# Attention pipeline re-staged to four groups in flight, with a three-slot logit area in PSUM and new instruction orders on the tensor, vector and scalar engines

A Trainium2 kernel in raw Bass, reviewed for correctness before it was run.

## The reference

~~~python
import numpy as np
import jax
import jax.numpy as jnp
def _softmax(x, axis=-1):
    return jax.nn.softmax(x, axis=axis)
def _gelu(x):
    return jax.nn.gelu(x, approximate=True)
def _silu(x):
    return jax.nn.silu(x)
def _sigmoid(x):
    return jax.nn.sigmoid(x)
def _layernorm(x, axis=-1, eps=1e-05):
    m = jnp.mean(x, axis=axis, keepdims=True)
    v = jnp.var(x, axis=axis, keepdims=True)
    return (x - m) / jnp.sqrt(v + eps)
def _scatter_add(tgt, idx, src, axis=0):
    return tgt.at[idx].add(src)
def _segment_sum(src, seg, n):
    return jax.ops.segment_sum(src, seg, n)
kernel_name = 'mk_gnn_resnorm_d2_gnn_r8_95a7a4'
def setup_inputs(seed: int=0):
    np.random.seed(seed)
    _w = jnp.asarray
    def _rec_inputs():
        import jax
        import jax.numpy as jnp
        _gk = jax.random.key(seed)
        x = -0.0003713 + 1 * jax.random.normal(jax.random.fold_in(_gk, 1), (12500, 128), jnp.float32)
        _s = jax.random.randint(jax.random.fold_in(_gk, 2), (200000,), 0, 12500, jnp.int32)
        _d = jax.random.randint(jax.random.fold_in(_gk, 3), (200000,), 0, 12500, jnp.int32)
        _loop = jnp.arange(12500, dtype=jnp.int32)
        src = jnp.concatenate([_s, _d, _loop])
        dst = jnp.concatenate([_d, _s, _loop])
        _o = jnp.argsort(dst, stable=True)
        src = src[_o]
        dst = dst[_o]
        edge_attr_64 = -7.08334e-05 + 0.999895 * jax.random.normal(jax.random.fold_in(_gk, 12), (412500, 64), jnp.float32)
        edge_weight = jax.random.uniform(jax.random.fold_in(_gk, 14), (412500,), jnp.float32, 0.0, 1)
        return (x, src, dst, edge_attr_64, edge_weight)
    x, src, dst, edge_attr_64, edge_weight = _rec_inputs()
    def _L0_gnn_setup():
        import jax, jax.numpy as jnp
        import numpy as np
        N_NODES = 12500
        N_EDGES = 200000
        EMB = 128
        key = jax.random.key(seed)
        k1, k2, k3, k4, k5, k6 = jax.random.split(key, 6)
        embeddings = jax.random.normal(k1, (N_NODES, EMB), dtype=jnp.float32)
        edge_row = jax.random.randint(k2, (N_EDGES,), 0, N_NODES, dtype=jnp.int32)
        edge_col = jax.random.randint(k3, (N_EDGES,), 0, N_NODES, dtype=jnp.int32)
        edge_val = jax.random.uniform(k4, (N_EDGES,), dtype=jnp.float32)
        W1 = jax.random.normal(k5, (EMB, EMB), dtype=jnp.float32) * (1.0 / np.sqrt(EMB))
        W2 = jax.random.normal(k6, (EMB, EMB), dtype=jnp.float32) * (1.0 / np.sqrt(EMB))
        return {'embeddings': embeddings, 'edge_row': edge_row, 'edge_col': edge_col, 'edge_val': edge_val, 'W1': W1, 'W2': W2}
    _L0_gnn_all = _L0_gnn_setup()
    _L0_gnn_in = {k: v for k, v in _L0_gnn_all.items() if k in ('W1', 'W2')}
    del _L0_gnn_all
    def _L1_gnn_setup():
        import jax, jax.numpy as jnp
        import numpy as np
        N, E, D, H, ED = (6250, 75000, 128, 8, 64)
        DH = D // H
        SCALE = DH ** (-0.5)
        key = jax.random.key(seed)
        ks = jax.random.split(key, 12)
        s = 1.0 / np.sqrt(D)
        se = 1.0 / np.sqrt(ED)
        return {'x': jax.random.normal(ks[0], (N, D), jnp.float32), 'edge_attr': jax.random.normal(ks[1], (E, ED), jnp.float32), 'Wq': jax.random.uniform(ks[2], (D, D), jnp.float32, -s, s), 'bq': jnp.zeros((D,), jnp.float32), 'Wk': jax.random.uniform(ks[3], (D, D), jnp.float32, -s, s), 'bk': jnp.zeros((D,), jnp.float32), 'Wv': jax.random.uniform(ks[4], (D, D), jnp.float32, -s, s), 'bv': jnp.zeros((D,), jnp.float32), 'We': jax.random.uniform(ks[5], (ED, D), jnp.float32, -se, se), 'be': jnp.zeros((D,), jnp.float32), 'Wo': jax.random.uniform(ks[6], (D, D), jnp.float32, -s, s), 'bo': jnp.zeros((D,), jnp.float32), 'edge_index': jax.random.randint(ks[7], (2, E), 0, N, jnp.int32)}
    _L1_gnn_all = _L1_gnn_setup()
    _L1_gnn_in = {k: v for k, v in _L1_gnn_all.items() if k in ('Wq', 'bq', 'Wk', 'bk', 'Wv', 'bv', 'We', 'be', 'Wo', 'bo')}
    del _L1_gnn_all
    return {'x': x, 'src': src, 'dst': dst, 'edge_attr_64': edge_attr_64, 'edge_weight': edge_weight, 'L0_gnn_W1': _L0_gnn_in['W1'], 'L0_gnn_W2': _L0_gnn_in['W2'], 'L1_gnn_Wq': _L1_gnn_in['Wq'], 'L1_gnn_bq': _L1_gnn_in['bq'], 'L1_gnn_Wk': _L1_gnn_in['Wk'], 'L1_gnn_bk': _L1_gnn_in['bk'], 'L1_gnn_Wv': _L1_gnn_in['Wv'], 'L1_gnn_bv': _L1_gnn_in['bv'], 'L1_gnn_We': _L1_gnn_in['We'], 'L1_gnn_be': _L1_gnn_in['be'], 'L1_gnn_Wo': _L1_gnn_in['Wo'], 'L1_gnn_bo': _L1_gnn_in['bo']}
def reference(x, src, dst, edge_attr_64, edge_weight, L0_gnn_W1, L0_gnn_W2, L1_gnn_Wq, L1_gnn_bq, L1_gnn_Wk, L1_gnn_bk, L1_gnn_Wv, L1_gnn_bv, L1_gnn_We, L1_gnn_be, L1_gnn_Wo, L1_gnn_bo):
    import jax
    import jax.numpy as jnp
    def _L0_gnn_ref(embeddings, edge_row, edge_col, edge_val, W1, W2):
        import jax, jax.numpy as jnp
        import numpy as np
        N_NODES = 12500
        N_EDGES = 200000
        EMB = 128
        gathered = embeddings[edge_col] * edge_val[:, None]
        relevant = jax.ops.segment_sum(gathered, edge_row, num_segments=N_NODES)
        non_interactive = relevant @ W1
        interactive = relevant * embeddings @ W2
        return non_interactive + interactive
    def _L1_gnn_ref(x, edge_attr, Wq, bq, Wk, bk, Wv, bv, We, be, Wo, bo, edge_index):
        import jax, jax.numpy as jnp
        import numpy as np
        N, E, D, H, ED = (6250, 75000, 128, 8, 64)
        DH = D // H
        SCALE = DH ** (-0.5)
        src, dst = (edge_index[0], edge_index[1])
        n = x.shape[0]
        q = (x @ Wq + bq).reshape(n, H, DH)
        k = (x @ Wk + bk).reshape(n, H, DH)
        v = (x @ Wv + bv).reshape(n, H, DH)
        e = (edge_attr @ We + be).reshape(-1, H, DH)
        q_dst = q[dst]
        k_src = k[src]
        logits = ((q_dst * k_src).sum(-1) + (q_dst * e).sum(-1)) * SCALE
        m = jax.ops.segment_max(logits, dst, num_segments=n)
        ex = jnp.exp(logits - m[dst])
        denom = jax.ops.segment_sum(ex, dst, num_segments=n)
        attn = ex / denom[dst]
        messages = attn[..., None] * v[src]
        out = jax.ops.segment_sum(messages, dst, num_segments=n)
        out = out.reshape(n, D)
        return out @ Wo + bo
    edge_index = jnp.stack([src, dst])
    x = _layernorm(x + _L0_gnn_ref(x, src, dst, edge_weight, L0_gnn_W1, L0_gnn_W2), axis=-1)
    x = _layernorm(x + _L1_gnn_ref(x, edge_attr_64, L1_gnn_Wq, L1_gnn_bq, L1_gnn_Wk, L1_gnn_bk, L1_gnn_Wv, L1_gnn_bv, L1_gnn_We, L1_gnn_be, L1_gnn_Wo, L1_gnn_bo, edge_index), axis=-1)
    return x
_drawn_inputs = setup_inputs
def setup_inputs(seed=0):
    import zlib
    import numpy as np
    out = dict(_drawn_inputs(seed))
    spreads = {'L1_gnn_bq': (0.0, 0.8),
     'L1_gnn_bk': (0.0, 0.8),
     'L1_gnn_bv': (0.0, 0.1),
     'L1_gnn_be': (0.0, 0.8),
     'L1_gnn_bo': (0.0, 0.1)}
    factors = {'edge_attr_64': 2.721, 'L1_gnn_We': 2.712}
    for name, (base, spread) in spreads.items():
        noise = np.random.default_rng([zlib.crc32(name.encode()), seed]).standard_normal(out[name].shape)
        drawn = base * np.exp(spread * noise) if base else spread * noise
        out[name] = jnp.asarray(drawn.astype(out[name].dtype))
    for name, factor in factors.items():
        out[name] = (out[name] * factor).astype(out[name].dtype)
    return out
~~~

## The kernel before

This version passed the check below.

Parts that the change does not touch are left out, as marked.

~~~python
from contextlib import ExitStack
import concourse.bass as bass
from concourse import mybir
F32 = mybir.dt.float32
I32 = mybir.dt.int32
BF16 = mybir.dt.bfloat16
ALU = mybir.AluOpType
ACT = mybir.ActivationFunctionType
AX_X = mybir.AxisListType.X
P = 128
G = 8
REPLICAS = 4
BIG = 1.0e30
EPS = 1.0e-5
NB = 4 * P
FAR = 180.0
TO_128 = 1.5 * 2.0 ** 30
def load_starts(eng, regs, words, top):
    eng.load(regs, words)
    return [eng.snap(r, min_val=0, max_val=top) for r in regs]
class Step:
    def __init__(self, u, k, unroll):
# ... lines 23 to 51 left out
def build_gnn(nc, x, src, dst, edge_attr, edge_weight, W1, W2, Wq, bq, Wk, bk, Wv, bv, We, be, Wo, bo, out):
    N, D = x.shape
    E, ED = edge_attr.shape
    H = 8
    DH = D // H
    SCALE = float(DH) ** -0.5
    assert D == P and ED == 64 and N >= NB
    NG = -(-E // (G * P))
    T = NG * G
    NC = -(-T // P)
    TP = NC * P
    PAD_DST = N + P
    FULL_ROWS = E // P
    TAIL = E - FULL_ROWS * P
    LAST = N - P
    GP = G * P
    dst_pad = nc.dram_tensor("dst_pad", (1 + TP * P + 1,), I32).ap()
    src_flat = nc.dram_tensor("src_flat", (TP * P,), F32).ap()
    rel_flat = nc.dram_tensor("rel_flat", (TP * P,), BF16).ap()
    marks = nc.dram_tensor("marks", (TP, 4, P), F32).ap()
    whole = nc.dram_tensor("whole", (2, TP), F32).ap()
    src_cols = nc.dram_tensor("src_cols", (P, TP), I32).ap()
    neg_cols = nc.dram_tensor("neg_cols", (P, TP), F32).ap()
    starts = nc.dram_tensor("starts", (TP,), I32).ap()
    firsts = nc.dram_tensor("firsts", (TP,), I32).ap()
    rel_sum = [nc.dram_tensor(f"rel_sum{r}", (N + P, D), F32).ap() for r in range(REPLICAS)]
    x1_rows = nc.dram_tensor("x1_rows", (N, D), F32).ap()
    q_rows = nc.dram_tensor("q_rows", (N, D), F32).ap()
    kv_rows = nc.dram_tensor("kv_rows", (N, 2 * D), F32).ap()
    with ExitStack() as outer:
        passed = outer.enter_context(nc.semaphore("passed"))
        def keep(name, shape, dt=F32):
            return outer.enter_context(nc.sbuf_tensor(name, shape, dt))
# ... lines 85 to 87 left out
        with ExitStack() as mid:
            def sb(name, shape, dt=F32):
                return mid.enter_context(nc.sbuf_tensor(name, shape, dt))
# ... lines 91 to 101 left out
def prepare(nc, e):
    N, E, NC, TP = e["N"], e["E"], e["NC"], e["TP"]
    FULL_ROWS, TAIL, PAD_DST, LAST = e["FULL_ROWS"], e["TAIL"], e["PAD_DST"], e["LAST"]
# ... lines 105 to 110 left out
    FC = FULL_ROWS // P
    FR = FULL_ROWS - FC * P
    ZC = 7
    ZW = (N + P) // ZC
    assert ZW * ZC == N + P
    with ExitStack() as ctx:
        def sb(name, shape, dt=F32):
            return ctx.enter_context(nc.sbuf_tensor(name, shape, dt))
        def sem(name):
            return ctx.enter_context(nc.semaphore(name))
# ... lines 121 to 133 left out
        psum = [ctx.enter_context(nc.psum_tensor(f"turn{i}", [P, 512], F32)) for i in range(2)]
# ... lines 135 to 260 left out
def neighbours(nc, e):
    N, D, NG, T, GP, LAST = e["N"], e["D"], e["NG"], e["T"], e["GP"], e["LAST"]
# ... lines 263 to 265 left out
    with ExitStack() as ctx:
        def sb(name, shape, dt=F32):
            return ctx.enter_context(nc.sbuf_tensor(name, shape, dt))
        def sem(name):
            return ctx.enter_context(nc.semaphore(name))
# ... lines 271 to 282 left out
        coef_ps = [ctx.enter_context(nc.psum_tensor(f"coef_ps{i}", [P, 4, P], F32)) for i in range(2)]
        sum_ps = [ctx.enter_context(nc.psum_tensor(f"sum_ps{i}", [P, 4, P], F32)) for i in range(2)]
# ... lines 285 to 288 left out
        PER = G // REPLICAS
# ... lines 290 to 423 left out
def nodes_one(nc, e):
    N, D = e["N"], e["D"]
# ... lines 426 to 428 left out
    NK = N // NB + 1
    BLOCKS = 4
    TAIL = (NK - BLOCKS) % BLOCKS + BLOCKS
    with ExitStack() as ctx:
        def sb(name, shape, dt=F32):
            return ctx.enter_context(nc.sbuf_tensor(name, shape, dt))
        def ps(name):
            return ctx.enter_context(nc.psum_tensor(name, [P, 4, P], F32))
        def sem(name):
            return ctx.enter_context(nc.semaphore("n1_" + name))
# ... lines 439 to 462 left out
        CH = 4 + 4 + 1
        def nodes_of(s):
            return bass.ds(s.g * NB if s.before(NK - 1) else N - NB, NB)
        with nc.Block() as block:
# ... lines 467 to 526 left out
            def _(pe):
# ... lines 528 to 543 left out
                def turn_x1(s):
                    pe.wait_ge(x1_ready, s.g * 4 + 4)
                    for j in range(4):
                        mm = nc.tensor.transpose(x1_ps[:, j, :], x1[:, s.turn(2), j, :], ident[:])
                    mm.then_inc(x1_turned, 1)
                def through_qkv(s):
                    pe.wait_ge(x1_out, s.g + 1)
# ... lines 551 to 600 left out
PERIOD = (("q", 1, 2), ("q", 1, 3), ("attr", 2, 0), ("q", 2, 0), ("q", 2, 1), ("attr", 2, 1))
GROUPS = 3
class Group:
    def __init__(self, u, k, counts=None, landed=None):
        self.u, self.k, self.counts, self.bytes = u, k, counts, landed
    def plus(self, d):
        return Group(self.u, self.k + d, self.counts, self.bytes)
    @property
    def g(self):
        return self.u * GROUPS + self.k
    def is_from(self, n):
        return self.counts is not None or self.k >= n
    def is_under(self, n):
        return self.counts is not None or self.k < n
    @property
    def slot(self):
        return self.k % GROUPS
    def count(self, per=1, less=0):
        done = per * (self.k + 1) - less
        return done if self.counts is None else self.counts[per, done]
    def landed(self, per):
        turn = self.k // GROUPS + 1
        return per * turn if self.bytes is None else self.bytes[per, turn]
def groups(eng, n, head, tail, counts, landed, body):
    assert head % GROUPS == 0 and (n - head - tail) % GROUPS == 0
    for k in range(head):
# ... lines 627 to 641 left out
def attention_and_out(nc, e):
    N, D, H = e["N"], e["D"], e["H"]
    with ExitStack() as ctx:
        def sb(name, shape, dt=F32):
            return ctx.enter_context(nc.sbuf_tensor(name, shape, dt))
# ... lines 647 to 650 left out
def attention(nc, e, acc, den_lane):
    N, D, H, DH, ED = e["N"], e["D"], e["H"], e["DH"], e["ED"]
    LAST, E, SCALE = e["LAST"], e["E"], e["SCALE"]
# ... lines 654 to 658 left out
    A, B, U, S = 16, 4, 8, 4
    NG = -(-E // (A * P))
    UP, AP = U * P, A * P
    LAST_ROW = (NG - 1) * AP
    LONG = (E - LAST_ROW) // P
    SHORT = E - LAST_ROW - LONG * P
    assert S < LONG < U and 0 < SHORT and NG * A <= e["TP"]
    HEAD = GROUPS
    TAIL = (NG - HEAD - 3) % GROUPS + 3
    Q = 32
    def has(g):
        return g.is_from(0) and g.is_under(NG)
    with ExitStack() as ctx:
        def sb(name, shape, dt=F32):
            return ctx.enter_context(nc.sbuf_tensor(name, shape, dt))
        def sem(name):
            return ctx.enter_context(nc.semaphore("at_" + name))
# ... lines 676 to 706 left out
        decay = sb("decay", [P, 2])
        below = sb("below", [P, P])
        weight = sb("weight", [P, 3, P])
        msg = sb("msg", [P, 2, S, D])
        ke_ps = [ctx.enter_context(nc.psum_tensor(f"ke_ps{i}", [P, S, P], F32)) for i in range(2)]
        ring_ps = [ctx.enter_context(nc.psum_tensor(f"ring_ps{i}", [P, S, P], F32)) for i in range(2)]
        out_ps = ctx.enter_context(nc.psum_tensor("out_ps", [P, 2, S, P], F32))
        logit_bank = ctx.enter_context(nc.psum_tensor("logit_ps", [P, 512], F32))
        misc = ctx.enter_context(nc.psum_tensor("misc_ps", [P, 512], F32))
        logit_ps = logit_bank[:, 0:P]
        weight_ps = misc[:, 0:P]
        ends_ps = misc[0:H, P:P + 2 * A]
        flow_ps = misc[:, P + 64:P + 64 + 2 * (A + 1)]
        drop_ps = misc[:, P + 128:P + 130]
        setup_in, c_a, c_b, const_ready, head_t = (sem(n) for n in (
            "setup_in", "c_a", "c_b", "const_ready", "head_t"))
        def by_slot(name, n=GROUPS):
            return [sem(f"{name}{i}") for i in range(n)]
        cols_in, words_in, mark_in, rel_in = (by_slot(n) for n in ("cols_in", "words_in", "mark_in", "rel_in"))
        put_dist = sem("put_dist")
        kv_in = by_slot("kv_in", 2 * GROUPS)
# ... lines 728 to 739 left out
        with nc.Block() as block:
# ... lines 741 to 746 left out
            def _(pool):
# ... lines 748 to 756 left out
                pool.memset(acc[:, 0, :], 0.0).then_inc(const_ready, 1)
                pool.memset(carry[:], -BIG).then_inc(const_ready, 1)
            @block.vector
            def _(dve):
                nc.vector.memset(head_in[:], 0.0).then_inc(c_b, 1)
                nc.vector.memset(row_tile[:], 1.0).then_inc(c_b, 1)
                dve.wait_ge(c_b, 2)
                nc.vector.memset(head_in[:, 0, 0:H], 1.0).then_inc(c_b, 1)
                nc.vector.tensor_reduce(row_head[:], ident[:].rearrange("p (r h) -> p h r", h=H), AX_X, ALU.add
                                        ).then_inc(c_b, 1)
# ... lines 767 to 771 left out
                for k in range(1, B):
                    nc.vector.tensor_copy(head_in[:, k, k * H:(k + 1) * H], head_in[:, 0, 0:H]).then_inc(c_b, 1)
                nc.vector.tensor_copy(both.rearrange("p (s q) -> p s q", q=Q),
                                      head_in[:, 0:1, :].to_broadcast([P, S, Q])).then_inc(c_b, 1)
                nc.vector.memset(acc[:, 1, :], 0.0).then_inc(c_b, 1)
                dve.wait_ge(c_b, 12)
            @block.tensor
            def _(pe):
                pe.wait_ge(c_b, 11)
                nc.tensor.transpose(misc[0:H, 0:P], row_head[:], ident[:]).then_inc(head_t, 1)
                nc.tensor.transpose(misc[0:H, P:2 * P], head_in[:, 0, 0:H], ident[:]).then_inc(head_t, 1)
                nc.tensor.transpose(misc[0:H, 2 * P:3 * P], peak[:, 0:H], ident[:]).then_inc(head_t, 1)
                nc.tensor.transpose(misc[:, 3 * P:4 * P], both, ident[:]).then_inc(head_t, 1)
            @block.scalar
# ... lines 786 to 791 left out
        with nc.Block() as block:
            @block.sync
            def _(sp):
                regs = [sp.alloc_register(f"q_start{j}") for j in range(U)]
                def load_cols(n):
                    i = n.slot
                    if n.is_from(3):
                        for u in range(2):
                            wait_alone(sp, kv_in[2 * i + u], n.plus(-3).landed(16 * U), passed)
                    tiles = bass.ds(n.g * A, A)
                    sp.dma_start(src_idx[:, i, :], src_cols[:, tiles]).then_inc(cols_in[i], 16)
                    sp.dma_start(q_start[:, i, :], starts[tiles].rearrange("(a t) -> a t", a=1)).then_inc(cols_in[i], 16)
                def load_attr(n, u):
                    wait_alone(sp, attr_filled[u], n.plus(-1).count(), passed)
                    if n.is_under(NG - 1):
                        rows = edge_attr[bass.ds(n.g * AP, AP), :].rearrange("(s q p) f -> q p s f", q=B, p=P)
# ... lines 808 to 820 left out
                def load_rel(n):
                    i = n.slot
                    wait_alone(sp, pick_ready[1], n.plus(-3).count(2), passed)
                    for h in range(2):
                        sp.dma_start(rel[h * ED:(h + 1) * ED, i, :], rel_flat[bass.ds(n.g * AP, AP)].rearrange(
                            "(a e) -> a e", a=1).to_broadcast([ED, AP])).then_inc(rel_in[i], 16)
                def load_q(n, u):
                    i = n.slot
                    wait_alone(sp, q_filled[2 * u + 1], n.plus(-1).count(), passed)
                    if u == 0:
                        wait_alone(sp, cols_in[i], n.landed(32), passed)
# ... lines 832 to 849 left out
            def _(pool):
                def body(n):
                    i = n.slot
                    wait_alone(pool, cols_in[i], n.landed(32), passed)
                    for u in range(2):
                        if n.is_from(3):
                            wait_alone(pool, msg_ready[1], n.plus(-3).count(2, 1 - u), passed)
                        for k in range(2):
                            for s in range(S):
# ... lines 859 to 865 left out
            def _(pe):
                def bank_free(kind, n, k):
# ... lines 868 to 870 left out
                    return ring_ps[place_of(kind, k)[0] % 2]
                def attr_fill(n, u):
                    full = n.is_under(NG - 1)
                    loads = 2 if full else sum(LAST_ROW + (s * B + 2 * u + h) * P < E for s in range(S) for h in range(2))
# ... lines 875 to 879 left out
                    for s in range(S):
                        mm = nc.tensor.transpose(to[:, s, :], attr[:, u, s, :, :].rearrange("p h f -> p (h f)"), ident[:])
                    mm.then_inc(attr_filled[u], 1)
                def q_fill(n, k):
                    u = k // 2
                    pe.wait_ge(q_in[u], n.count(16 * U))
                    pe.wait_ge(pick_ready[k % 2], n.count(2, 1 - u))
                    to = bank_free("q", n, k)
                    for s in range(S):
                        mm = nc.tensor.matmul(to[:, s, :], q_win[:, u, k % 2 * S + s, :], pick[:, k % 2, s, :],
                                              start=True, stop=True)
                    mm.then_inc(q_filled[k], 1)
                def keys(n, u):
                    slot = 2 * n.slot + u
                    pe.wait_ge(kv_in[slot], n.landed(16 * U))
                    pe.wait_ge(attr_drained[u], n.count())
                    wait(pe, prod_ready[2 * u - 1], n.plus(u - 1).count())
                    for k in range(2):
                        for s in range(S):
                            nc.tensor.matmul(ke_ps[k][:, s, :], kv[:, slot, k * S + s, 0:D], ident[:], start=(s == 0),
                                             stop=False, is_transpose=True)
                    for k in range(2):
                        half = slice(k * ED, (k + 1) * ED)
                        nc.tensor.matmul(ke_ps[k][:].rearrange("p s e -> p (s e)"), we[half, :],
                                         attr_t[half, :, :].rearrange("p s e -> p (s e)"), start=False, stop=True
                                         ).then_inc(ke_done[2 * u + k], 1)
                def logits(n, k):
                    pe.wait_ge(prod_ready[k], n.count())
                    if k == 0:
                        wait(pe, below_ready, n.plus(-1).count())
                    for s in range(S):
                        mm = nc.tensor.matmul(logit_ps[s * Q:(s + 1) * Q, :], head_in[:, k, :], prod[:, k % 2, s, :],
                                              start=(k == 0), stop=(k == B - 1))
                    if k % 2:
                        mm.then_inc(logit_done[k // 2], 1)
                def gather_ends(n):
                    wait(pe, weight_ready, n.plus(-1).count())
                    pe.wait_ge(ends_ready, n.count())
                    nc.tensor.matmul(ends_ps, row_head[:], ends[:], start=True, stop=True).then_inc(ends_done, 1)
                def spread_carry(n):
                    pe.wait_ge(carry_ready, n.count(2))
                    nc.tensor.matmul(flow_ps, row_head_t[:], carry[:, n.slot, :], start=True, stop=True
                                     ).then_inc(flow_done, 1)
                def spread_drop(n):
                    pe.wait_ge(drop_ready, n.count())
                    nc.tensor.matmul(drop_ps[:, 0:1], head_of_t[:], drop[:], start=True, stop=True)
                    nc.tensor.matmul(drop_ps[:, 1:2], den_of_t[:], drop[:], start=True, stop=True
                                     ).then_inc(drop_done, 1)
                def turn_weight(n):
                    pe.wait_ge(exp_ready, n.count())
                    nc.tensor.transpose(weight_ps, below[:], ident[:]).then_inc(weight_turned, 1)
                def out_bank(c, k):
                    pe.wait_ge(msg_ready[k % 2], c.count(2, 1 - k // 2))
                    pe.wait_ge(put_ready[k % 2], c.count(2, 1 - k // 2))
                    wait(pe, summed[k - 1][S - 1], c.plus(-(k == 0)).count())
                    for s in range(S):
                        lanes = slice(s * Q + k * H, s * Q + (k + 1) * H)
                        nc.tensor.matmul(out_ps[s * Q:s * Q + H, 1, s, :], weight[:, c.slot, lanes], put[:, k % 2, s, :],
                                         start=True, stop=True)
                    for s in range(S):
                        mm = nc.tensor.matmul(out_ps[:, 0, s, :], msg[:, k % 2, s, :], put[:, k % 2, s, :],
                                              start=True, stop=True)
                    mm.then_inc(out_done[k], 1)
                def body(c):
                    n, m = c.plus(1), c.plus(2)
                    old, mid, new = has(c), has(n), has(m)
                    if mid:
                        q_fill(n, 2)
                    if old:
                        out_bank(c, 0)
                    if mid:
                        keys(n, 1)
                        q_fill(n, 3)
                    if old:
                        out_bank(c, 1)
                    if new:
                        attr_fill(m, 0)
                    if mid:
                        logits(n, 2)
                        logits(n, 3)
                    if new:
                        q_fill(m, 0)
                    if old:
                        out_bank(c, 2)
                    if mid:
                        gather_ends(n)
                    if new:
                        keys(m, 0)
                        q_fill(m, 1)
                    if mid:
                        spread_carry(n)
                    if old:
                        out_bank(c, 3)
                    if new:
                        attr_fill(m, 1)
                    if mid:
                        spread_drop(n)
                    if new:
                        logits(m, 0)
                        logits(m, 1)
                    if mid:
                        turn_weight(n)
                body(Group(0, -2))
                body(Group(0, -1))
                groups(pe, NG, HEAD, TAIL, {1: range(6), 2: range(1, 11), 32: range(96, 161, 32),
                                            16 * U: range(32 * U, 80 * U + 1, 16 * U)}, ((16 * U, 1), (16 * U, 2)), body)
            @block.vector
            def _(dve):
                regs = [dve.alloc_register(f"window{j}") for j in range(S)]
                first_reg = [dve.alloc_register("first_node")]
                def picks(n, k):
                    i = n.slot
                    if k == 0:
                        dve.wait_ge(rel_in[i], n.landed(32))
                    tiles = rel[:, i, :].rearrange("p (s q e) -> p q s e", q=B, e=P)[:, k]
                    nc.vector.tensor_scalar(pick[:, k % 2], tiles, part[:, 0:1], None, ALU.is_equal
                                            ).then_inc(pick_ready[k % 2], 1)
                def products(n, k):
                    dve.wait_ge(ke_done[k], n.count())
                    dve.wait_ge(q_drained[k], n.count())
                    wait(dve, logit_done[1 - k // 2], n.plus(-(k < 2)).count())
                    nc.vector.tensor_tensor(prod[:, k % 2], ke_ps[k % 2][:], q_edge[:, k % 2], ALU.mult
                                            ).then_inc(prod_ready[k], 1)
                def scan_forward(n):
                    b = n.slot
                    dve.wait_ge(logit_done[1], n.count())
                    dve.wait_ge(mark_in[b], n.landed(32))
                    nc.vector.tensor_tensor_scan(fwd, mark[:, b, 0, :], logit_ps, -BIG, ALU.add, ALU.max
                                                 ).then_inc(swept_fwd, 1)
                def scan_back(n):
                    b = n.slot
                    dve.wait_ge(swept_fwd, n.count())
                    nc.vector.tensor_tensor_scan(both[:, ::-1], mark[:, b, 1, ::-1], fwd[:, ::-1], -BIG,
                                                 ALU.add, ALU.max).then_inc(swept_both, 1)
                    nc.vector.tensor_copy(carry[:, b, 0:1], carry[:, (b + 2) % GROUPS, A:A + 1]).then_inc(swept_both, 1)
                def place_ends(n):
                    dve.wait_ge(swept_both, n.count(2))
                    pair = swept[:].rearrange("p a e -> p (a e)")[:, P - 1:P + 1]
                    nc.vector.tensor_tensor(ends[:].rearrange("p (a t) -> p a t", a=2),
                                            row_tile[:].rearrange("p (a t) -> p a t", a=1).to_broadcast([P, 2, A]),
                                            pair.rearrange("p (a t) -> p a t", t=1).to_broadcast([P, 2, A]), ALU.mult
                                            ).then_inc(ends_ready, 1)
                def carry_over(n):
                    b = n.slot
                    dve.wait_ge(ends_done, n.count())
                    nc.vector.tensor_tensor_scan(carry[:, b, 1:A + 1], whole_row[:, b, 0, :], ends_ps[:, 0:A],
                                                 carry[:, b, 0:1], ALU.add, ALU.max).then_inc(carry_ready, 1)
                    nc.vector.tensor_tensor_scan(carry[:, b, A + 1:2 * A + 1][:, ::-1], whole_row[:, b, 1, ::-1],
                                                 ends_ps[:, A:2 * A][:, ::-1], -BIG, ALU.add, ALU.max
                                                 ).then_inc(carry_ready, 1)
                def row_inflow(n):
                    dve.wait_ge(flow_done, n.count())
                    nc.vector.tensor_tensor_reduce(
                        out=scrap[:, 0:A], in0=flow_ps[:, 0:A], in1=row_tile[:], scale=1.0, scalar=0.0,
                        op0=ALU.mult, op1=ALU.add, accum_out=inflow[:, 0:1]).then_inc(inflow_ready, 1)
                    nc.vector.tensor_tensor_reduce(
                        out=scrap[:, A:2 * A], in0=flow_ps[:, A + 2:2 * A + 2], in1=row_tile[:], scale=1.0,
                        scalar=0.0, op0=ALU.mult, op1=ALU.add, accum_out=inflow[:, 1:2]).then_inc(inflow_ready, 1)
                def row_peaks(n):
                    b = n.slot
                    dve.wait_ge(inflow_ready, n.count(2))
                    nc.vector.scalar_tensor_tensor(out=below[:], in0=mark[:, b, 2, :], scalar=inflow[:, 0:1],
                                                   in1=both, op0=ALU.add, op1=ALU.max).then_inc(peak_half, 1)
                    dve.wait_ge(peak_half, n.count())
                    nc.vector.scalar_tensor_tensor(out=peak[:], in0=mark[:, b, 3, :], scalar=inflow[:, 1:2],
                                                   in1=below[:], op0=ALU.add, op1=ALU.max).then_inc(peak_ready, 1)
                    dve.wait_ge(peak_ready, n.count())
                    nc.vector.scalar_tensor_tensor(
                        out=drop[:], in0=carry[:, b, 0:1], scalar=mark[0:H, b, 0, 0:1], in1=peak[0:H, 0:1],
                        op0=ALU.add, op1=ALU.subtract).then_inc(drop_ready, 1)
                    nc.vector.tensor_tensor(below[:], logit_ps, peak[:], ALU.subtract).then_inc(below_ready, 1)
                def messages(c, k):
                    dve.wait_ge(weight_ready, c.count())
                    wait(dve, out_done[k - 2], c.plus(-(k < 2)).count())
                    slot = 2 * c.slot + k // 2
                    heads = weight[:, c.slot, :].rearrange("p (s l) -> p s l", l=Q)[:, :, k * H:(k + 1) * H]
                    nc.vector.tensor_tensor(
                        msg[:, k % 2].rearrange("p s (h d) -> p s h d", d=DH),
                        kv[:, slot, k % 2 * S:(k % 2 + 1) * S, D:2 * D].rearrange("p s (h d) -> p s h d", d=DH),
                        heads.rearrange("p s (h a) -> p s h a", a=1).to_broadcast([P, S, H, DH]), ALU.mult
                    ).then_inc(msg_ready[k % 2], 1)
                def add_bank(c, k):
                    tiles = window[0:1, c.slot, :].rearrange("a (s q) -> a q s", q=B)[:, k]
                    start = load_starts(dve, regs, tiles, LAST)
# ... lines 1064 to 1066 left out
                    for s in range(S):
                        if s == 0:
                            wait(dve, summed[k - 1][S - 1], c.plus(-(k == 0)).count())
                        else:
                            dve.wait_ge(summed[k][s - 1], c.count())
                        win = acc[:, :, bass.ds(start[s], P)]
                        nc.vector.tensor_tensor(win, win, out_ps[:, :, s, :], ALU.add).then_inc(summed[k][s], 1)
                def carry_decay(c):
                    i = c.slot
                    wait_alone(dve, words_in[i], c.landed(48), passed)
                    first, = load_starts(dve, first_reg, first_row[0:1, i:i + 1], N - 1)
                    dve.wait_ge(weight_ready, c.count())
                    wait(dve, summed[B - 1][S - 1], c.plus(-1).count())
                    column = acc[:, :, bass.ds(first, 1)]
                    nc.vector.tensor_tensor(column, column, decay[:].rearrange("p (a o) -> p a o", o=1), ALU.mult
                                            ).then_inc(decayed, 1)
                def body(c):
                    n, m = c.plus(1), c.plus(2)
                    old, mid, new = has(c), has(n), has(m)
                    if old:
                        messages(c, 1)
                        carry_decay(c)
                        add_bank(c, 0)
                    if mid:
                        products(n, 2)
                    if new:
                        picks(m, 0)
                    if old:
                        messages(c, 2)
                    if mid:
                        products(n, 3)
                    if new:
                        picks(m, 1)
                    if old:
                        add_bank(c, 1)
                    if mid:
                        scan_forward(n)
                        scan_back(n)
                        place_ends(n)
                    if old:
                        messages(c, 3)
                        add_bank(c, 2)
                    if mid:
                        carry_over(n)
                    if new:
                        products(m, 0)
                        picks(m, 2)
                    if mid:
                        row_inflow(n)
                        row_peaks(n)
                    if new:
                        products(m, 1)
                        picks(m, 3)
                    if old:
                        add_bank(c, 3)
                    if mid:
                        messages(n, 0)
                body(Group(0, -2))
                body(Group(0, -1))
                groups(dve, NG, HEAD, TAIL, {1: range(6), 2: (4, 6, 8)}, ((32, 1), (32, 2), (48, 1)), body)
            @block.scalar
            def _(act):
                def load_words(n):
                    i = n.slot
                    wait_alone(act, summed[B - 1][S - 1], n.plus(-3).count(), passed)
                    tiles = bass.ds(n.g * A, A)
                    act.dma_start(neg_rel[:, i, :], neg_cols[:, tiles]).then_inc(words_in[i], 16)
                    act.dma_start(window[:, i, :], starts[tiles].rearrange("(a t) -> a t", a=1)).then_inc(words_in[i], 16)
                    act.dma_start(first_row[:, i:i + 1], firsts[bass.ds(n.g * A, 1)].rearrange("(a t) -> a t", a=1)
                                  ).then_inc(words_in[i], 16)
                def load_marks(n):
                    b = n.slot
                    wait_alone(act, below_ready, n.plus(-3).count(), passed)
                    act.dma_start(mark[:, b, :, :].rearrange("p m e -> p (m e)"),
                                  marks[bass.ds(n.g * A, A)].rearrange("t (a m) e -> t a (m e)", a=1).to_broadcast(
                                      [A, H, 4 * P])).then_inc(mark_in[b], 16)
                    act.dma_start(whole_row[:, b, :, :], whole[:, bass.ds(n.g * A, A)].rearrange(
                        "(a w) j -> a w j", a=1).to_broadcast([H, 2, A])).then_inc(mark_in[b], 16)
                def attr_drain(n, u):
                    act.wait_ge(attr_filled[u], n.count())
                    nc.scalar.activation(attr_t[:], ring_ps[place_of("attr", u)[0] % 2][:], ACT.Copy
                                         ).then_inc(attr_drained[u], 1)
                def q_drain(n, k):
                    wait(act, prod_ready[k - 2], n.plus(-(k < 2)).count())
                    act.wait_ge(q_filled[k], n.count())
                    nc.scalar.activation(q_edge[:, k % 2], ring_ps[place_of("q", k)[0] % 2][:], ACT.Copy
                                         ).then_inc(q_drained[k], 1)
                def put_masks(c, k):
                    i = c.slot
                    act.wait_ge(words_in[i], c.landed(48))
                    wait(act, out_done[k - 2], c.plus(-(k < 2)).count())
                    for s in range(S):
                        j = s * B + k
# ... lines 1160 to 1162 left out
                    nc.scalar.activation(put[:, k % 2], put[:, k % 2], ACT.Relu, scale=-1.0, bias=1.0
                                         ).then_inc(put_ready[k % 2], 1)
                def exponents(n):
                    act.wait_ge(drop_done, n.count())
                    wait(act, decayed, n.plus(-1).count())
                    nc.scalar.activation(decay[:], drop_ps, ACT.Exp, scale=SCALE)
                    act.wait_ge(below_ready, n.count())
                    nc.scalar.activation(below[:], below[:], ACT.Exp, scale=SCALE).then_inc(exp_ready, 1)
                def weight_copy(n):
                    act.wait_ge(weight_turned, n.count())
                    nc.scalar.activation(weight[:, n.slot, :], weight_ps, ACT.Copy).then_inc(weight_ready, 1)
                def body(c):
                    n, m = c.plus(1), c.plus(2)
                    old, mid, new = has(c), has(n), has(m)
                    if old:
                        put_masks(c, 1)
                    if mid:
                        q_drain(n, 2)
                    if old:
                        put_masks(c, 2)
                    if new:
                        load_words(m)
                        load_marks(m)
                    if mid:
                        q_drain(n, 3)
                    if new:
                        attr_drain(m, 0)
                        q_drain(m, 0)
                    if old:
                        put_masks(c, 3)
                    if mid:
                        put_masks(n, 0)
                    if new:
                        q_drain(m, 1)
                        attr_drain(m, 1)
                    if mid:
                        exponents(n)
                        weight_copy(n)
                body(Group(0, -2))
                body(Group(0, -1))
                groups(act, NG, HEAD, TAIL, {1: range(6), 2: range(5, 11), A: range(S, 4 * A, S)}, ((48, 1), (48, 2)), body)
def nodes_two(nc, e, acc, den_lane):
    N, D, x1_rows, out = e["N"], e["D"], e["x1_rows"], e["out"]
    with ExitStack() as ctx:
        def sb(name, shape, dt=F32):
            return ctx.enter_context(nc.sbuf_tensor("n2_" + name, shape, dt))
        def sem(name):
            return ctx.enter_context(nc.semaphore("n2_" + name))
        wo = sb("wo", [P, D])
        bo = sb("bo", [P, D])
# ... lines 1213 to 1221 left out
        y_ps = ctx.enter_context(nc.psum_tensor("n2_y_ps", [P, 4, P], F32))
        den_ps = ctx.enter_context(nc.psum_tensor("n2_den_ps", [P, NB], F32))
        w_in, in_x, den_done, att_ready, y_done, y_read, var_ready, rooted, res_ready, stored, chain = (sem(n) for n in (
            "w_in", "in_x", "den_done", "att_ready", "y_done", "y_read", "var_ready", "rooted", "res_ready", "stored", "chain"))
        CH = 1 + 1 + 4 + 4 + 1
        with nc.Block() as block:
# ... lines 1228 to 1237 left out
            def _(dve):
                dve.wait_ge(w_in, 32)
                def body(i, row0):
# ... lines 1241 to 1247 left out
                    nc.vector.tensor_tensor(xo[:], xb[:], bo[:].rearrange("p (a d) -> p a d", a=1)
                                            .to_broadcast([P, 4, D]), ALU.add).then_inc(y_read, 1)
                    dve.wait_ge(y_read, i + 1)
                    dve.wait_ge(y_done, i + 1)
# ... lines 1252 to 1257 left out
            def _(pe):
                pe.wait_ge(w_in, 32)
                def body(i, row0):
# ... lines 1261 to 1266 left out
                    for j in range(4):
                        mm = nc.tensor.matmul(y_ps[:, j, :], rows[:, j, :], wo[:], start=True, stop=True)
                    mm.then_inc(y_done, 1)
                node_steps(pe, N, body)
            @block.scalar
# ... lines 1272 to 1285 left out
_INS = ["x", "src", "dst", "edge_attr_64", "edge_weight", "L0_gnn_W1", "L0_gnn_W2", "L1_gnn_Wq", "L1_gnn_bq",
        "L1_gnn_Wk", "L1_gnn_bk", "L1_gnn_Wv", "L1_gnn_bv", "L1_gnn_We", "L1_gnn_be", "L1_gnn_Wo", "L1_gnn_bo"]
def kernel(**inputs):
# ... lines 1289 to 1293 left out
    for name in _INS:
        a = np.ascontiguousarray(inputs[name])
        arrays[f"in_{name}"] = a
        args.append(nc.dram_tensor(f"in_{name}", a.shape, mybir.dt.from_np(a.dtype), kind="ExternalInput").ap())
    out = nc.dram_tensor("out", inputs["x"].shape, F32, kind="ExternalOutput").ap()
# ... lines 1299 to 1302 left out
~~~

## The change

The change takes the softmax chain of a group (carry spread, row peaks, drop, exponent, weight turn) out of the body in which its logits finish and runs it one body later. The last two output banks move one body later again, so long waits on one engine are filled with work for other groups. Logits get three column slots in `logit_bank`, so a new group no longer waits for its predecessor's `below_ready`. The count tables are shifted to match, and a final `body(Group(0, NG))` drains the last group.

~~~diff
--- before.py
+++ after.py
@@ -712,10 +712,11 @@
         ring_ps = [ctx.enter_context(nc.psum_tensor(f"ring_ps{i}", [P, S, P], F32)) for i in range(2)]
         out_ps = ctx.enter_context(nc.psum_tensor("out_ps", [P, 2, S, P], F32))
         logit_bank = ctx.enter_context(nc.psum_tensor("logit_ps", [P, 512], F32))
         misc = ctx.enter_context(nc.psum_tensor("misc_ps", [P, 512], F32))
-        logit_ps = logit_bank[:, 0:P]
         weight_ps = misc[:, 0:P]
+        def logits_of(n):
+            return logit_bank[:, n.slot * P:(n.slot + 1) * P]
         ends_ps = misc[0:H, P:P + 2 * A]
         flow_ps = misc[:, P + 64:P + 64 + 2 * (A + 1)]
         drop_ps = misc[:, P + 128:P + 130]
         setup_in, c_a, c_b, const_ready, head_t = (sem(n) for n in (
@@ -904,12 +905,12 @@
                                          attr_t[half, :, :].rearrange("p s e -> p (s e)"), start=False, stop=True
                                          ).then_inc(ke_done[2 * u + k], 1)
                 def logits(n, k):
                     pe.wait_ge(prod_ready[k], n.count())
-                    if k == 0:
-                        wait(pe, below_ready, n.plus(-1).count())
+                    if k == 0 and n.is_from(3):
+                        pe.wait_ge(below_ready, n.plus(-3).count())
                     for s in range(S):
-                        mm = nc.tensor.matmul(logit_ps[s * Q:(s + 1) * Q, :], head_in[:, k, :], prod[:, k % 2, s, :],
+                        mm = nc.tensor.matmul(logits_of(n)[s * Q:(s + 1) * Q, :], head_in[:, k, :], prod[:, k % 2, s, :],
                                               start=(k == 0), stop=(k == B - 1))
                     if k % 2:
                         mm.then_inc(logit_done[k // 2], 1)
                 def gather_ends(n):
@@ -940,50 +941,51 @@
                         mm = nc.tensor.matmul(out_ps[:, 0, s, :], msg[:, k % 2, s, :], put[:, k % 2, s, :],
                                               start=True, stop=True)
                     mm.then_inc(out_done[k], 1)
                 def body(c):
-                    n, m = c.plus(1), c.plus(2)
-                    old, mid, new = has(c), has(n), has(m)
+                    p, n, m = c.plus(-1), c.plus(1), c.plus(2)
+                    done, old, mid, new = has(p), has(c), has(n), has(m)
                     if mid:
                         q_fill(n, 2)
+                    if done:
+                        out_bank(p, 2)
                     if old:
-                        out_bank(c, 0)
+                        spread_carry(c)
                     if mid:
                         keys(n, 1)
                         q_fill(n, 3)
-                    if old:
-                        out_bank(c, 1)
+                    if done:
+                        out_bank(p, 3)
                     if new:
                         attr_fill(m, 0)
+                    if old:
+                        spread_drop(c)
                     if mid:
                         logits(n, 2)
                         logits(n, 3)
                     if new:
                         q_fill(m, 0)
                     if old:
-                        out_bank(c, 2)
+                        turn_weight(c)
+                    if new:
+                        keys(m, 0)
+                        q_fill(m, 1)
+                    if old:
+                        out_bank(c, 0)
                     if mid:
                         gather_ends(n)
                     if new:
-                        keys(m, 0)
-                        q_fill(m, 1)
-                    if mid:
-                        spread_carry(n)
+                        attr_fill(m, 1)
                     if old:
-                        out_bank(c, 3)
-                    if new:
-                        attr_fill(m, 1)
-                    if mid:
-                        spread_drop(n)
+                        out_bank(c, 1)
                     if new:
                         logits(m, 0)
                         logits(m, 1)
-                    if mid:
-                        turn_weight(n)
                 body(Group(0, -2))
                 body(Group(0, -1))
-                groups(pe, NG, HEAD, TAIL, {1: range(6), 2: range(1, 11), 32: range(96, 161, 32),
+                groups(pe, NG, HEAD, TAIL, {1: range(6), 2: range(10), 32: range(96, 161, 32),
                                             16 * U: range(32 * U, 80 * U + 1, 16 * U)}, ((16 * U, 1), (16 * U, 2)), body)
+                body(Group(0, NG))
             @block.vector
             def _(dve):
                 regs = [dve.alloc_register(f"window{j}") for j in range(S)]
                 first_reg = [dve.alloc_register("first_node")]
@@ -1003,9 +1005,9 @@
                 def scan_forward(n):
                     b = n.slot
                     dve.wait_ge(logit_done[1], n.count())
                     dve.wait_ge(mark_in[b], n.landed(32))
-                    nc.vector.tensor_tensor_scan(fwd, mark[:, b, 0, :], logit_ps, -BIG, ALU.add, ALU.max
+                    nc.vector.tensor_tensor_scan(fwd, mark[:, b, 0, :], logits_of(n), -BIG, ALU.add, ALU.max
                                                  ).then_inc(swept_fwd, 1)
                 def scan_back(n):
                     b = n.slot
                     dve.wait_ge(swept_fwd, n.count())
@@ -1046,9 +1048,9 @@
                     dve.wait_ge(peak_ready, n.count())
                     nc.vector.scalar_tensor_tensor(
                         out=drop[:], in0=carry[:, b, 0:1], scalar=mark[0:H, b, 0, 0:1], in1=peak[0:H, 0:1],
                         op0=ALU.add, op1=ALU.subtract).then_inc(drop_ready, 1)
-                    nc.vector.tensor_tensor(below[:], logit_ps, peak[:], ALU.subtract).then_inc(below_ready, 1)
+                    nc.vector.tensor_tensor(below[:], logits_of(n), peak[:], ALU.subtract).then_inc(below_ready, 1)
                 def messages(c, k):
                     dve.wait_ge(weight_ready, c.count())
                     wait(dve, out_done[k - 2], c.plus(-(k < 2)).count())
                     slot = 2 * c.slot + k // 2
@@ -1080,51 +1082,53 @@
                     column = acc[:, :, bass.ds(first, 1)]
                     nc.vector.tensor_tensor(column, column, decay[:].rearrange("p (a o) -> p a o", o=1), ALU.mult
                                             ).then_inc(decayed, 1)
                 def body(c):
-                    n, m = c.plus(1), c.plus(2)
-                    old, mid, new = has(c), has(n), has(m)
-                    if old:
-                        messages(c, 1)
-                        carry_decay(c)
-                        add_bank(c, 0)
+                    p, n, m = c.plus(-1), c.plus(1), c.plus(2)
+                    done, old, mid, new = has(p), has(c), has(n), has(m)
+                    if done:
+                        messages(p, 3)
                     if mid:
                         products(n, 2)
                     if new:
                         picks(m, 0)
                     if old:
-                        messages(c, 2)
+                        row_inflow(c)
+                        row_peaks(c)
+                    if done:
+                        add_bank(p, 2)
                     if mid:
                         products(n, 3)
                     if new:
                         picks(m, 1)
+                    if done:
+                        add_bank(p, 3)
                     if old:
-                        add_bank(c, 1)
+                        carry_decay(c)
                     if mid:
                         scan_forward(n)
                         scan_back(n)
                         place_ends(n)
                     if old:
-                        messages(c, 3)
-                        add_bank(c, 2)
-                    if mid:
-                        carry_over(n)
+                        messages(c, 0)
                     if new:
                         products(m, 0)
                         picks(m, 2)
+                    if old:
+                        messages(c, 1)
+                        add_bank(c, 0)
                     if mid:
-                        row_inflow(n)
-                        row_peaks(n)
+                        carry_over(n)
                     if new:
                         products(m, 1)
                         picks(m, 3)
                     if old:
-                        add_bank(c, 3)
-                    if mid:
-                        messages(n, 0)
+                        add_bank(c, 1)
+                        messages(c, 2)
                 body(Group(0, -2))
                 body(Group(0, -1))
-                groups(dve, NG, HEAD, TAIL, {1: range(6), 2: (4, 6, 8)}, ((32, 1), (32, 2), (48, 1)), body)
+                groups(dve, NG, HEAD, TAIL, {1: range(6), 2: (2, 4, 6, 8)}, ((32, 1), (32, 2), (48, 1)), body)
+                body(Group(0, NG))
             @block.scalar
             def _(act):
                 def load_words(n):
                     i = n.slot
@@ -1171,37 +1175,38 @@
                 def weight_copy(n):
                     act.wait_ge(weight_turned, n.count())
                     nc.scalar.activation(weight[:, n.slot, :], weight_ps, ACT.Copy).then_inc(weight_ready, 1)
                 def body(c):
-                    n, m = c.plus(1), c.plus(2)
-                    old, mid, new = has(c), has(n), has(m)
-                    if old:
-                        put_masks(c, 1)
+                    p, n, m = c.plus(-1), c.plus(1), c.plus(2)
+                    done, old, mid, new = has(p), has(c), has(n), has(m)
+                    if done:
+                        put_masks(p, 3)
                     if mid:
                         q_drain(n, 2)
+                        q_drain(n, 3)
+                    if new:
+                        attr_drain(m, 0)
                     if old:
-                        put_masks(c, 2)
+                        exponents(c)
+                        put_masks(c, 0)
+                    if new:
+                        q_drain(m, 0)
+                    if old:
+                        weight_copy(c)
                     if new:
                         load_words(m)
                         load_marks(m)
-                    if mid:
-                        q_drain(n, 3)
-                    if new:
-                        attr_drain(m, 0)
-                        q_drain(m, 0)
                     if old:
-                        put_masks(c, 3)
-                    if mid:
-                        put_masks(n, 0)
+                        put_masks(c, 1)
                     if new:
                         q_drain(m, 1)
                         attr_drain(m, 1)
-                    if mid:
-                        exponents(n)
-                        weight_copy(n)
+                    if old:
+                        put_masks(c, 2)
                 body(Group(0, -2))
                 body(Group(0, -1))
-                groups(act, NG, HEAD, TAIL, {1: range(6), 2: range(5, 11), A: range(S, 4 * A, S)}, ((48, 1), (48, 2)), body)
+                groups(act, NG, HEAD, TAIL, {1: range(6), A: range(0, 45, S)}, ((48, 0), (48, 1)), body)
+                body(Group(0, NG))
 def nodes_two(nc, e, acc, den_lane):
     N, D, x1_rows, out = e["N"], e["D"], e["x1_rows"], e["out"]
     with ExitStack() as ctx:
         def sb(name, shape, dt=F32):
~~~

## The check

The check is the build for the chip, then a run in the instruction-level simulator with its race detector on. The run must end, and the outputs must be finite and agree with the reference within bounds. The ways it can end:

A. it passes
B. a data race: two accesses to the same memory (SBUF, PSUM or DRAM) that nothing orders, a PSUM bank conflict among them
C. a semaphore race: a wait that different increments can meet, or an increment or clear that is not ordered with a wait and can change what the wait sees
D. deadlock or hang: instructions wait on each other for ever, whether the build finds the cycle, the simulator stops, or the run times out
E. NaN or inf turns up in an output or on the way
F. wrong values: finite, but they differ from the reference by more than the check allows
G. a read of memory that was never written or still holds another tile's data, or an access out of bounds
H. the build refuses the kernel: no space, an operand or instruction that the hardware rules do not allow, or a check of the builder such as low-precision accumulation
I. the chip stops the program with an error

## The review, before the run

**Count tables.** In the loop `c.k` is 0..2, so `p.k` is -1..1 and `m.k` is 2..4.
- Per 1, the values span 0..5, which `range(6)` covers.
- PE per 2: `out_bank(p, 2)` and `out_bank(p, 3)` need 0, 2, 4, `out_bank(c, 0)` and `out_bank(c, 1)` need 1, 3, 5, `spread_carry(c)` needs 2, 4, 6, and `q_fill` reaches 9. `range(10)` holds all of them.
- DVE per 2: `row_peaks(c)` needs 2, 4, 6 and `place_ends(n)` needs 4, 6, 8. All are listed.
- ACT: `put_masks(p, 3)` needs `landed(48)` at turns 0 and 1, which are listed. The entries for A match 0..44 if the unseen lines count four per mask.

**Drain.** `body(Group(0, NG))` runs only `out_bank(p, 2)` and `(p, 3)`, `messages(p, 3)`, `add_bank(p, 2)` and `(p, 3)`, and `put_masks(p, 3)`. Nothing is left over.

**Deadlock.** One body was followed across the engines.
- `out_bank(p, 3)` needs `add_bank(p, 2)`, which sits behind `row_peaks(c)`. That needs `spread_carry(c)`, earlier on PE.
- `carry_decay(c)` needs `weight_ready(c)`. That needs `turn_weight(c)`, which follows `logits(n, 3)` and `q_fill(m, 0)`; their DVE inputs come before `carry_decay`.
- `gather_ends(n)` needs `place_ends(n)`, before `messages(c, 0)`. No cycle was found.

**Buffers used again.**
- `below`, `drop`: `carry_decay(c)` waits for `weight_ready(c)` before the next `row_peaks`.
- `weight`, `carry`, `mark`: three slots outlive their last readers. `load_marks(m)` waits for `below_ready` of `p`.
- `window`, `neg_rel`: `load_words(m)` waits for `summed[3][3]` of `p`.
- `kv`: released by `msg_ready[1]`, whose order per group is unchanged.
- `decay`: applied after `add_bank(p, 3)` and before `add_bank(c, 0)`.
- `misc` bank: still serial. `gather_ends(n)` waits for `weight_ready(c)`, then carry, flow, drop and weight follow in turn.
- Ring order and `pick` reuse are unchanged.

**Accumulation bits.** `start=(k == 0)` clears the bank's bits, but a group's k=0..3 finish before the next group's k=0. Finished data survives.

**Logit bank, the least trusted place.** `logit_bank` is `[P, 512]` F32, exactly one 2 KiB bank, and all three slots lie in it. Distinct columns remove the overwrite hazard, not the bank hazard. The Trainium skill's PSUM page says that TensorE and VectorE on one bank and quadrant at once collide even at disjoint columns. Every PE write here must therefore be ordered against every DVE read, whichever slot.

- `logits(m, 0)` against `scan_forward(n)` and `row_peaks(c)`: ordered, since `prod_ready[0]` of `m` comes later on DVE.
- `row_peaks(c)` against the earlier `logits(n, 1)`: ordered through `logit_done[0]` in `products(n, 2)`.
- `logits(n, 2)` against `tensor_tensor(below[:], logits_of(n), peak[:], ...)` in `row_peaks(c)`: `prod_ready[2]` is raised by `products(n, 2)`, which precedes `row_peaks(c)`. `spread_drop(c)` waits for `drop_ready`, raised by the instruction just before that read.

For c ≥ 1 this last pair is saved indirectly. PE passes `out_bank(p, 3)`, which waits for `summed[2][3]` of `p`, and `add_bank(p, 2)` follows `row_peaks(c)` on DVE.

At c = 0 there is no `p`. PE runs `q_fill(1,2)`, `spread_carry(0)`, `keys(1,1)`, `q_fill(1,3)`, `attr_fill(2,0)`, `spread_drop(0)`, `logits(1,2)`. None of these waits for `below_ready(0)` or anything after it. `logits(1,2)` writes columns 128..255 on all four quadrants while DVE may still be reading columns 0..127 of that bank. The old wait on `below_ready` of `n.plus(-1)` closed this. The new one starts at group 3 and waits for a group three back.

The remaining doubt is whether the detector judges PSUM by bank or only by byte. The old `gather_ends` wait on `weight_ready`, hard to justify except by a shared bank, suggests by bank.

A 27%, B 62%, C 2%, D 4%, E 1%, F 2%, G 1%, H 1%, I 0%

Forecast: B

## The result

The version failed with a data race.

~~~text
PsumBankConflict: PSUM bank conflict (core 0): PE WRITE(logit_ps) and the earlier DVE READ(logit_ps) both use PSUM bank 6, partitions 0-31, and nothing orders them: the earlier instruction is DVE instruction #8301 and engine PE is only synchronized with DVE instructions through #8300. Two engines may not access one 2048-byte PSUM bank within the same 32-partition quadrant at the same time, reads included and whether or not their bytes overlap (here partitions 0-127 on DVE and 0-31 on PE): the bank is one single-ported RAM per partition and the hardware does not arbitrate. On trn2 the NEFF runs to completion and NRT reports TRAINIUM_NC_ERROR_TYPE_PSUM_COLLISION (NRT_EXEC_COMPLETED_WITH_ERR, code 1004), a colliding read can return corrupted data and a colliding Activation or DVE write is mostly dropped; measured for every pairing of a PE write, an Activation read or write and a DVE read or write in one block, clean across quadrants and across banks. Order the two with a semaphore wait, or put them on different banks. (neuron-cc's scheduler fences such pairs, in a pass concourse does not run; Tile serializes the accesses to each PSUM bank.)
Prior Instruction I-6949 : DVE TensorTensor out=[dt.float32@below_set:[[128, 128], [1, 128]]] in=[dt.float32@logit_ps_set:[[512, 128], [1, 128]], dt.float32@peak_set:[[128, 128], [1, 128]]] op=AluOpType.subtract  update:S[at_below_ready]++1
Current Instruction I-5595 :  PE Matmult wait:S[at_prod_ready2]>=2 out=[dt.float32@logit_ps_set+128:[[512, 32], [1, 128]]] in=[dt.float32@prod_set:[[1024, 128], [1, 128]], dt.float32@head_in_set+64:[[128, 128], [1, 32]]] start_tensor_calc=False stop_tensor_calc=False tile_size=(128, 32) tile_position=(0, 0) 
~~~

## The repair

A later version passed the same check. Against the failing version:

~~~diff
--- before.py
+++ after.py
@@ -900,20 +900,22 @@
                             nc.tensor.matmul(ke_ps[k][:, s, :], kv[:, slot, k * S + s, 0:D], ident[:], start=(s == 0),
                                              stop=False, is_transpose=True)
                     for k in range(2):
                         half = slice(k * ED, (k + 1) * ED)
                         nc.tensor.matmul(ke_ps[k][:].rearrange("p s e -> p (s e)"), we[half, :],
                                          attr_t[half, :, :].rearrange("p s e -> p (s e)"), start=False, stop=True
                                          ).then_inc(ke_done[2 * u + k], 1)
                 def logits(n, k):
                     pe.wait_ge(prod_ready[k], n.count())
-                    if k == 0 and n.is_from(3):
-                        pe.wait_ge(below_ready, n.plus(-3).count())
+                    if k == 0:
+                        wait(pe, swept_fwd, n.plus(-1).count())
+                    if k == 2:
+                        wait(pe, below_ready, n.plus(-1).count())
                     for s in range(S):
                         mm = nc.tensor.matmul(logits_of(n)[s * Q:(s + 1) * Q, :], head_in[:, k, :], prod[:, k % 2, s, :],
                                               start=(k == 0), stop=(k == B - 1))
                     if k % 2:
                         mm.then_inc(logit_done[k // 2], 1)
                 def gather_ends(n):
                     wait(pe, weight_ready, n.plus(-1).count())
                     pe.wait_ge(ends_ready, n.count())
                     nc.tensor.matmul(ends_ps, row_head[:], ends[:], start=True, stop=True).then_inc(ends_done, 1)
~~~

## Why

**The fault.** The change gives each group its own columns through `return logit_bank[:, n.slot * P:(n.slot + 1) * P]`. It then relaxes the PE wait in `logits` to `if k == 0 and n.is_from(3):` with `below_ready` of `n.plus(-3)`. `logit_bank` is `[P, 512]` F32, which is 2048 bytes per partition: one whole bank. The slots therefore differ in bytes but share a bank. The wait that was loosened had also kept PE writes apart from the DVE reads of the previous group.

**The instructions in the message.** The PE matmult waits for `S[at_prod_ready2]>=2`, so k = 2 and the group's count is 2: group 1. Two operands agree. The output is at `logit_ps_set+128`, which is slot 1, and the weights are at `head_in_set+64`, which is `head_in[:, 2, :]` with rows of 32. The output covers partitions 0-31, so s = 0. The DVE instruction is the subtract in `row_peaks` that writes `below` and raises `below_ready`. It reads from column 0, slot 0, which in this trip is group 0. The trip is thus the body with c = 0.

**The order of events.** On DVE that body runs `products(n, 2)`, then `row_inflow(c)` and `row_peaks(c)`. The semaphore `prod_ready[2]` is raised before the subtract. On PE the body runs `q_fill(n, 2)`, `spread_carry(c)`, `keys(n, 1)`, `q_fill(n, 3)`, `attr_fill(m, 0)`, `spread_drop(c)` and `logits(n, 2)`. The latest DVE event among their waits is `drop_ready`, raised by the instruction just before the subtract. That fits the tool's words that PE is synchronized "only" through #8300 while the read is #8301.

For c of 1 or more, `out_bank(p, 3)` comes earlier on PE and waits for `summed[2][S - 1]` of `p`. `add_bank(p, 2)` raises it, and DVE runs that after `row_peaks(c)`. At c = 0 there is no `p`, so that cover is missing.

**The repair.** The lines `if k == 2:` and `wait(pe, below_ready, n.plus(-1).count())` remove the fault. They make `logits(1, 2)` wait for the subtract of group 0 itself. This is a real ordering and not a silenced check. It closes no cycle: `row_peaks(c)` needs `products(n, 2)` and `spread_carry(c)`, and nothing that PE issues from `logits(n, 2)` on. The later version passed.

The other new wait, `swept_fwd` of `n.plus(-1)` at k = 0, is not what removes the reported conflict. In the DVE order shown, `scan_forward(n)` precedes `products(m, 0)`, whose `prod_ready[0]` already gates `logits(m, 0)`. The dropped wait on the group three back was likewise already implied by that order.

Moving the slots to separate banks was not open without freeing others. `ke_ps` takes two banks, `ring_ps` two, `out_ps` two, `logit_ps` one and `misc` one, which is all eight.

**Not settled.** The body of `wait` is left out, so its handling of a group before the first is not visible. No run shows the k = 2 wait without the k = 0 wait.

## On a chip

Yes, where the two accesses overlap in time. The Trainium skill's PSUM page reports that TensorE and VectorE on one bank and quadrant raise `PSUM_COLLISION` (status 1004) even at disjoint columns, and that the colliding read mostly returns wrong data, which here would corrupt `below` for group 0. No chip run is shown, but once `drop_ready` is raised the code lets PE reach the write after only the two small matmuls of `spread_drop`, while DVE may be in the read.

## The review in hindsight

The review was right on the letter, the pair of instructions and the trip. The deciding step was to treat the three slots as one 2 KiB bank and then test PE writes against DVE reads of it, whichever slot they touch. For the pair `logits(n, 2)` and the subtract in `row_peaks(c)` it found that trips with c of 1 or more are saved indirectly, through `out_bank(p, 3)`. It then asked what happens where `p` does not exist, and walked the PE order at c = 0.

The doubt that kept 27% on a pass was whether the detector judges by bank or by byte, and the tool text settles that for the bank. The review had already pointed to the code that suggested it: the `gather_ends` wait on `weight_ready`, between disjoint columns of `misc`. No real flaw in the reasoning stands out.

## What to carry to other kernels

When a PSUM buffer is split into slots so that a wait can be loosened, check whether the slots lie in one 2 KiB bank. Distinct columns remove the overwrite hazard but not the conflict between engines on that bank and quadrant. List every access by one engine against every access by another, reads against reads included, and name the semaphore that orders each pair. Repeat this for the first trips of a software pipeline, where the stage that supplies the ordering in steady state may not exist yet.
